# # Reordering of work on four engines around the attention head, the attention-to-FFN hand-over and the expert pipeline, with the final expert sums folded into the output turn

A Trainium2 kernel in raw Bass, reviewed for correctness before it was run.

## The reference

~~~python
import numpy as np
import jax
import jax.numpy as jnp
def _softmax(x, axis=-1):
    return jax.nn.softmax(x, axis=axis)
def _gelu(x):
    return jax.nn.gelu(x, approximate=True)
def _silu(x):
    return jax.nn.silu(x)
def _sigmoid(x):
    return jax.nn.sigmoid(x)
def _layernorm(x, axis=-1, eps=1e-05):
    m = jnp.mean(x, axis=axis, keepdims=True)
    v = jnp.var(x, axis=axis, keepdims=True)
    return (x - m) / jnp.sqrt(v + eps)
def _scatter_add(tgt, idx, src, axis=0):
    return tgt.at[idx].add(src)
def _segment_sum(src, seg, n):
    return jax.ops.segment_sum(src, seg, n)
kernel_name = 'mk_xattn_ffn_d1_seqx_r8_773ff0'
def setup_inputs(seed: int=0):
    np.random.seed(seed)
    _w = jnp.asarray
    def _rec_inputs():
        import jax
        import jax.numpy as jnp
        _rk = jax.random.key(seed)
        x = -0.0002928 + 1 * jax.random.normal(jax.random.fold_in(_rk, 1), (8, 128, 128), jnp.float32)
        _lenS = 128 - jax.random.randint(jax.random.fold_in(_rk, 7), (8,), 0, max(1, 128 // 4) + 1, jnp.int32)
        _lenS2 = 128 - jax.random.randint(jax.random.fold_in(_rk, 8), (8,), 0, max(1, 128 // 4) + 1, jnp.int32)
        _ctx_1024P = jax.random.normal(jax.random.fold_in(_rk, 11), (8, 16, 128), jnp.float32)
        _ctx_1024c = jax.random.dirichlet(jax.random.fold_in(_rk, 511), 0.3 * jnp.ones((16,), jnp.float32), (8, 128))
        _ctx_1024t = jnp.einsum('bsk,bkd->bsd', _ctx_1024c, _ctx_1024P)
        _ctx_1024t = _ctx_1024t * jax.lax.rsqrt(jnp.mean(jnp.square(_ctx_1024t)) + 1e-12) * 0.953939
        ctx_1024 = -1.39393e-06 + 0.999914 * (_ctx_1024t + 0.3 * jax.random.normal(jax.random.fold_in(_rk, 611), (8, 128, 128), jnp.float32))
        return (x, ctx_1024)
    x, ctx_1024 = _rec_inputs()
    def _L0_xattn_setup():
        import jax, jax.numpy as jnp
        import numpy as np
        D_MODEL = 128
        NUM_HEADS = 16
        D_K = D_MODEL // NUM_HEADS
        key = jax.random.key(seed)
        ks = jax.random.split(key, 11)
        B, S, D = (2, 256, D_MODEL)
        s = 1.0 / np.sqrt(D)
        return {'query': jax.random.normal(ks[0], (B, S, D), jnp.float32), 'key': jax.random.normal(ks[1], (B, S, D), jnp.float32), 'value': jax.random.normal(ks[2], (B, S, D), jnp.float32), 'Wq': jax.random.normal(ks[3], (D, D), jnp.float32) * s, 'bq': jnp.zeros((D,), jnp.float32), 'Wk': jax.random.normal(ks[4], (D, D), jnp.float32) * s, 'bk': jnp.zeros((D,), jnp.float32), 'Wv': jax.random.normal(ks[5], (D, D), jnp.float32) * s, 'bv': jnp.zeros((D,), jnp.float32), 'Wo': jax.random.normal(ks[6], (D, D), jnp.float32) * s, 'bo': jnp.zeros((D,), jnp.float32)}
    _L0_xattn_all = _L0_xattn_setup()
    _L0_xattn_in = {k: v for k, v in _L0_xattn_all.items() if k in ('Wq', 'bq', 'Wk', 'bk', 'Wv', 'bv', 'Wo', 'bo')}
    del _L0_xattn_all
    def _L0_ffn_setup():
        import jax, jax.numpy as jnp
        import numpy as np
        E = 8
        K = 2
        C = 128
        F = 256
        EPS = 1e-05
        key = jax.random.key(seed)
        ks = jax.random.split(key, 6)
        x = jax.random.normal(ks[0], (2, 128, C), dtype=jnp.float32)
        ln_gamma = 1.0 + 0.02 * jax.random.normal(ks[1], (C,), dtype=jnp.float32)
        ln_beta = 0.02 * jax.random.normal(ks[2], (C,), dtype=jnp.float32)
        gate_w = jax.random.normal(ks[3], (E, C), dtype=jnp.float32) / np.sqrt(C)
        w1 = jax.random.normal(ks[4], (E, F, C), dtype=jnp.float32) / np.sqrt(C)
        w2 = jax.random.normal(ks[5], (E, C, F), dtype=jnp.float32) / np.sqrt(F)
        return {'x': x, 'ln_gamma': ln_gamma, 'ln_beta': ln_beta, 'gate_w': gate_w, 'w1': w1, 'w2': w2}
    _L0_ffn_all = _L0_ffn_setup()
    _L0_ffn_in = {k: v for k, v in _L0_ffn_all.items() if k in ('ln_gamma', 'ln_beta', 'gate_w', 'w1', 'w2')}
    del _L0_ffn_all
    return {'x': x, 'ctx_1024': ctx_1024, 'L0_xattn_Wq': _L0_xattn_in['Wq'], 'L0_xattn_bq': _L0_xattn_in['bq'], 'L0_xattn_Wk': _L0_xattn_in['Wk'], 'L0_xattn_bk': _L0_xattn_in['bk'], 'L0_xattn_Wv': _L0_xattn_in['Wv'], 'L0_xattn_bv': _L0_xattn_in['bv'], 'L0_xattn_Wo': _L0_xattn_in['Wo'], 'L0_xattn_bo': _L0_xattn_in['bo'], 'L0_ffn_ln_gamma': _L0_ffn_in['ln_gamma'], 'L0_ffn_ln_beta': _L0_ffn_in['ln_beta'], 'L0_ffn_gate_w': _L0_ffn_in['gate_w'], 'L0_ffn_w1': _L0_ffn_in['w1'], 'L0_ffn_w2': _L0_ffn_in['w2']}
def reference(x, ctx_1024, L0_xattn_Wq, L0_xattn_bq, L0_xattn_Wk, L0_xattn_bk, L0_xattn_Wv, L0_xattn_bv, L0_xattn_Wo, L0_xattn_bo, L0_ffn_ln_gamma, L0_ffn_ln_beta, L0_ffn_gate_w, L0_ffn_w1, L0_ffn_w2):
    import jax
    import jax.numpy as jnp
    def _L0_xattn_ref(query, key, value, Wq, bq, Wk, bk, Wv, bv, Wo, bo):
        import jax, jax.numpy as jnp
        import numpy as np
        D_MODEL = 128
        NUM_HEADS = 16
        D_K = D_MODEL // NUM_HEADS
        B, S, D = query.shape
        H, Dk = (NUM_HEADS, D_K)
        q = (query @ Wq + bq).reshape(B, S, H, Dk).transpose(0, 2, 1, 3)
        k = (key @ Wk + bk).reshape(B, S, H, Dk).transpose(0, 2, 1, 3)
        v = (value @ Wv + bv).reshape(B, S, H, Dk).transpose(0, 2, 1, 3)
        scores = jnp.einsum('bhqd,bhkd->bhqk', q, k) / jnp.sqrt(jnp.float32(Dk))
        attn = jax.nn.softmax(scores, axis=-1)
        out = jnp.einsum('bhqk,bhkd->bhqd', attn, v)
        out = out.transpose(0, 2, 1, 3).reshape(B, S, D)
        return out @ Wo + bo
    def _L0_ffn_ref(x, ln_gamma, ln_beta, gate_w, w1, w2):
        import jax, jax.numpy as jnp
        import numpy as np
        E = 8
        K = 2
        C = 128
        F = 256
        EPS = 1e-05
        B, T, Cc = x.shape
        xf = x.reshape(-1, Cc)
        mu = jnp.mean(xf, axis=-1, keepdims=True)
        var = jnp.var(xf, axis=-1, keepdims=True)
        rn = (xf - mu) * jax.lax.rsqrt(var + EPS) * ln_gamma + ln_beta
        logits = rn @ gate_w.T
        probs = jax.nn.softmax(logits, axis=-1)
        rw, sel = jax.lax.top_k(probs, K)
        comb = jnp.sum(jax.nn.one_hot(sel, E, dtype=xf.dtype) * rw[..., None], axis=1)
        h = jax.nn.gelu(jnp.einsum('nc,efc->enf', xf, w1), approximate=False)
        y = jnp.einsum('enf,ecf->enc', h, w2)
        out = jnp.einsum('enc,ne->nc', y, comb)
        return out.reshape(B, T, Cc)
    x = x + _L0_xattn_ref(_layernorm(x, axis=-1), ctx_1024, ctx_1024, L0_xattn_Wq, L0_xattn_bq, L0_xattn_Wk, L0_xattn_bk, L0_xattn_Wv, L0_xattn_bv, L0_xattn_Wo, L0_xattn_bo)
    x = x + _L0_ffn_ref(_layernorm(x, axis=-1), L0_ffn_ln_gamma, L0_ffn_ln_beta, L0_ffn_gate_w, L0_ffn_w1, L0_ffn_w2)
    return x
_drawn_inputs = setup_inputs
def setup_inputs(seed=0):
    import zlib
    import numpy as np
    out = dict(_drawn_inputs(seed))
    spreads = {'L0_xattn_bq': (0.0, 0.1),
     'L0_xattn_bk': (0.0, 2.0),
     'L0_xattn_bv': (0.0, 0.1),
     'L0_xattn_bo': (0.0, 0.1)}
    factors = {'L0_ffn_ln_gamma': 25.774, 'L0_ffn_ln_beta': 17.638}
    for name, (base, spread) in spreads.items():
        noise = np.random.default_rng([zlib.crc32(name.encode()), seed]).standard_normal(out[name].shape)
        drawn = base * np.exp(spread * noise) if base else spread * noise
        out[name] = jnp.asarray(drawn.astype(out[name].dtype))
    for name, factor in factors.items():
        out[name] = (out[name] * factor).astype(out[name].dtype)
    return out
~~~

## The kernel before

This version passed the check below.

Parts that the change does not touch are left out, as marked.

~~~python
from contextlib import ExitStack
import concourse.bass as bass
from concourse import mybir
F32 = mybir.dt.float32
F32R = mybir.dt.float32r
BF16 = mybir.dt.bfloat16
I32 = mybir.dt.int32
ALU = mybir.AluOpType
ACT = mybir.ActivationFunctionType
AX_X = mybir.AxisListType.X
P = 128
B, S, D = 8, 128, 128
H, DK = 16, 8
G = H // 2
E, F = 8, 256
FH = F // P
EPS = 1e-5
POOL_HI, POOL_MID = 2, 4
SEGS = 6
K_SEG_PART = (0, 1, 2, 0, 1, 0)
Q_SEG_PART = (0, 0, 0, 1, 1, 2)
VW = DK + 1
WIN = 128
VCOLS = H * VW + WIN - VW
HALF = 4
CH = 2
CB = B // CH
N = CB * S
UNITS = E * CH
def build(nc, x, ctxT, pack_k, pack_v, row, w1T, w2T, ones, comb_d, out):
    with ExitStack() as ctx:
        def sb(name, shape, dt=F32):
            return ctx.enter_context(nc.sbuf_tensor(name, shape, dt))
        def sem(name):
            return ctx.enter_context(nc.semaphore(name))
# ... lines 36 to 98 left out
        ps = ctx.enter_context(nc.psum_tensor("ps", [P, 8, 512], F32))
# ... lines 100 to 166 left out
        GATE_STEPS, GATE_EXP = 14, 7
        @block.sync
        def _(sp):
            x_v = x.rearrange("b s d -> s b d")
            for h in range(2):
# ... lines 172 to 177 left out
                if h == 0:
                    sp.dma_start(pv[:, :], pack_v).then_inc(in_pv, 16)
                    sp.dma_start(rw[:, :], row.broadcast_to([P, 2 * D + E * E])).then_inc(in_rw, 16)
            sp.dma_start(w1_raw[:, :, :], w1T.rearrange("e c f -> c e f")).then_inc(w1_in, 16)
            def segments(part, res, seg_part, h, hi, rst, lo, fill, done, others=(), wants=(0, 1, 2)):
                for want in wants:
                    s_ready = (hi, rst, lo)[want]
# ... lines 185 to 220 left out
            for ch in range(CH):
# ... lines 222 to 224 left out
                for pair in range(E // 2):
# ... lines 226 to 229 left out
                    sp.dma_start(cb[:, a, :].rearrange("p e n -> p (e n)"),
                                 src.broadcast_to([P, 2 * N])).then_inc(cb_in, 16)
                    sp.wait_ge(cb_in, 16 * (n + 1))
            out_v = out.rearrange("b s d -> s b d")
            for ch in range(CH):
                sp.wait_ge(acc_done, ch + 1)
                sp.dma_start(out_v[:, CB * ch:CB * (ch + 1), :], x_all[:, CB * ch:CB * (ch + 1), :]).then_inc(out_done, 16)
            sp.wait_ge(out_done, 16 * CH)
        @block.gpsimd
        def _(pool):
            steps = [0]
            def chained(ins, t=None):
                steps[0] += 1
                ins.then_inc(pool_step, 1)
                pool.wait_ge(pool_step, steps[0])
            for i, value in enumerate((EPS, -0.5, -1.0)):
                nc.gpsimd.memset(consts[:, i, :], value).then_inc(filled_c, 1)
            pool.wait_ge(filled_c, 3)
            nc.gpsimd.memset(q_res[:, :, 0:HALF, :].bitcast(I32), 0).then_inc(filled_q, 1)
            def inv_root(w, var, count):
# ... lines 250 to 254 left out
            def root1(h):
                pool.wait_ge(mv1_done, HALF * (h + 1))
                inv_root(half1(rs1, h), mv1[:, HALF * h:HALF * (h + 1), 1], chained).then_inc(rstd1_done, 1)
            root1(0)
            nc.gpsimd.memset(v_res[:, 0:HALF, :], 1.0).then_inc(filled_v, 1)
            nc.gpsimd.memset(k_res[:, :, HALF:B, :].bitcast(I32), 0).then_inc(filled_k, 1)
            pool.wait_ge(filled_k, 2)
            for j in range(2):
                nc.gpsimd.dma_start(k_res[64 * j + 6:64 * j + 8, :, :, :], ones).then_inc(in_kones, 16)
            root1(1)
            for s, part_ready in ((POOL_HI, hi_done[1]), (POOL_MID, mid_done[1])):
                pool.wait_ge(part_ready, 1)
                nc.gpsimd.dma_start(q_res[s:P:DK, :, 0:HALF, :].rearrange("p g b n -> p g (b n)"),
                                    q_part[:, Q_SEG_PART[s], 0:HALF * S]).then_inc(stack_qp, 16)
            nc.gpsimd.memset(q_res[:, :, HALF:B, :].bitcast(I32), 0).then_inc(filled_q, 1)
            nc.gpsimd.memset(v_res[:, HALF:B, :], 1.0).then_inc(filled_v, 1)
            nc.gpsimd.memset(ones_mat[:, :], 1.0).then_inc(filled_1, 1)
            pool.wait_ge(xn_done, B)
            pool.wait_ge(in_rw, 16)
            nc.gpsimd.tensor_tensor(x_all[:, :, :], x_all[:, :, :],
                                    bo_sb.rearrange("p (o d) -> p o d", o=1).broadcast_to([P, B, D]),
                                    ALU.add).then_inc(xb_done, 1)
            nc.gpsimd.memset(y_T[:, :, :], 0.0).then_inc(filled_y, 1)
            def split(hi, lo, raw, n, done):
                nc.gpsimd.tensor_copy(hi, raw).then_inc(wh_done, 1)
                pool.wait_ge(wh_done, n)
                nc.gpsimd.tensor_tensor(lo, raw, hi, ALU.subtract).then_inc(done, 1)
            def split1(e):
                split(w1_hi[:, e, :], w1_lo[:, e, :], w1_raw[:, e, :], e + 1, w1_done)
            def split2(e):
                a = bass.ds(e, 1)
                split(w2_hi[:, a, :, :], w2_lo[:, a, :, :], w2_raw[:, a, :, :], e + (E + 1), w2_done)
            pool.wait_ge(w1_in, 16)
            for e in range(E):
                split1(e)
            pool.wait_ge(w2_in, 16)
            for e in range(E // 2):
                split2(e)
            base = steps[0]
            CHAIN2 = 3
            def root2(t, c):
                u = c % 2
                b = both(t, c)
                pool.wait_ge(mv2_done, b + 1)
                k = [0]
                def count(ins):
                    k[0] += 1
                    ins.then_inc(pool_step, 1)
                    pool.wait_ge(pool_step, b * CHAIN2 + (base + k[0]))
                count(inv_root(rs2[u], mv2[u][:, 1:2], count))
                count(nc.gpsimd.tensor_tensor(rs2[u][:, 2, :], mv2[u][:, 0:1], consts[:, 2, 0:1], ALU.mult))
                nc.gpsimd.tensor_tensor(rs2[u][:, 3, :], rs2[u][:, 2, :], rs2[u][:, 1, :], ALU.mult)\
                    .then_inc(rstd2_done, 1)
                assert k[0] == CHAIN2, k[0]
            def x_lo(t, c):
                b = both(t, c)
                pool.wait_ge(xT_sb, b + 1)
                nc.gpsimd.tensor_tensor(xf_lo[:, bass.ds(b * S, S)], xf_T[:, bass.ds(b * S, S)], xf_hi[:, bass.ds(b * S, S)],
                                        ALU.subtract).then_inc(xlo_done, 1)
            def root3(b0, b1):
                pool.wait_ge(mv3_done, b1)
                inv_root(rs3[:, :, b0:b1], mv3[:, b0:b1, 1], chained).then_inc(rstd3_done, 1)
            last = B // 2 - 1
            root2(0, 0)
            with pool.Fori(0, B // 4) as t:
                for c in range(1, 3):
                    root2(t, c)
                    split2(2 * t + (c + E // 2 - 1))
                    x_lo(t, c - 1)
            steps[0] = base + (B // 2 + 1) * CHAIN2
            root3(0, CB)
            base += 1
            root2(last, -1)
            x_lo(last, -2)
            root2(last, 0)
            x_lo(last, -1)
            root2(last, 1)
            steps[0] = base + B * CHAIN2
            x_lo(last, 0)
            root3(CB, B - 1)
            root3(B - 1, B)
            x_lo(last, 1)
            def add_up(t, u, ch):
                k = 2 * t + u
                pool.wait_ge(yw_done, k + 1)
                after(pool, yT_done, k)
                nc.gpsimd.tensor_tensor(y_T[:, ch, :], y_w[u][:, :], y_T[:, ch, :], ALU.add).then_inc(yT_done, 1)
            pool.wait_ge(filled_y, 1)
            for u in range(2):
                add_up(0, u, 0)
            for ch in range(CH):
                with pool.Fori(max(1, E // 2 * ch), E // 2 * (ch + 1)) as t:
                    for u in range(2):
                        add_up(t, u, ch)
        @block.scalar
        def _(act):
            def hi_part(n, bank, bias, part, h):
                act.wait_ge(proj_done[n], 1)
                nc.scalar.activation(part[:, 0, HALF * S * h:HALF * S * (h + 1)], ps[:, bank, :], ACT.Identity,
                                     bias=bias).then_inc(hi_done[n], 1)
            def mid_part(n, part, h):
                act.wait_ge(rest_done[n], 1)
                nc.scalar.activation(part[:, 1, HALF * S * h:HALF * S * (h + 1)], rest[:, n, :],
                                     ACT.Identity).then_inc(mid_done[n], 1)
            def xnT_copy(h):
                act.wait_ge(xnT_done, h + 1)
                nc.scalar.activation(xn_T[:, HALF * S * h:HALF * S * (h + 1)], ps[:, 1 + 4 * h, :],
                                     ACT.Identity).then_inc(xnT_sb, 1)
            act.wait_ge(filled_c, 1)
            nc.scalar.activation(warm[:, :], consts[:, 0, 0:1], ACT.Exp).then_inc(warm_done, 1)
            act.wait_ge(in_pk, 16)
            hi_part(0, 0, bk_sb, k_part, 0)
            xnT_copy(0)
            mid_part(0, k_part, 0)
            hi_part(1, 2, bq_sb, q_part, 0)
            mid_part(1, q_part, 0)
            def exps(t, c, h):
                b = both(t, c)
                act.wait_ge(t_done, 2 * b + h + 1)
# ... lines 374 to 376 left out
            def second_norm(t, c):
                b = both(t, c)
                act.wait_ge(rstd2_done, b + 1)
                nc.scalar.activation(xf[c % 2][:, :], x_all[:, b, :], ACT.Identity, scale=rs2[c % 2][:, 1, :],
                                     bias=rs2[c % 2][:, 3, :]).then_inc(xf_done, 1)
            def rows_out(t, c):
                b = both(t, c)
# ... lines 384 to 386 left out
            def oT_copy(t, c):
                b = both(t, c)
                act.wait_ge(oT_done, b + 1)
                nc.scalar.activation(o_T[c % 2][:, :], ps_oT, ACT.Identity).then_inc(oT_sb, 1)
            def x_T(t, c):
                b = both(t, c)
                act.wait_ge(xT_done, b + 1)
                nc.scalar.activation(xf_hi[:, bass.ds(b * S, S)], ps_xT, ACT.Identity).then_inc(xhi_done, 1)
                nc.scalar.activation(xf_T[:, bass.ds(b * S, S)], ps_xT, ACT.Identity).then_inc(xT_sb, 1)
            def k_copy(t, c, h):
                after(act, t_done, 2 * (both(t, c) - 2) + h + 1)
                a = slice(4 * h, 4 * h + 4)
                nc.scalar.activation(k_st[c % 2][:, a, :], k_res[:, a, both(t, c), :], ACT.Identity)\
                    .then_inc(kst_done, 1)
            def exp_gate(ch):
                a = slice(CB * ch, CB * (ch + 1))
                act.wait_ge(gate_step, GATE_STEPS * ch + GATE_EXP)
                nc.scalar.activation(pr[:, a, :], lg[:, 0, a, :], ACT.Exp).then_inc(lexp_done, 1)
            hi_part(2, 4, bk_sb, k_part, 1)
            act.wait_ge(stack_k[0], 16 * SEGS)
            act.wait_ge(in_kones, 32)
            k_copy(0, 0, 0)
            k_copy(0, 0, 1)
            xnT_copy(1)
            mid_part(2, k_part, 1)
            k_copy(0, 1, 0)
            k_copy(0, 1, 1)
            hi_part(3, 5, bq_sb, q_part, 1)
            rows_out(0, 0)
            def step(t, c, b):
                if b == B - 1:
                    exp_gate(0)
                exps(t, c, 0)
                if b + 1 < B:
                    rows_out(t, c + 1)
                if b == 0:
                    mid_part(3, q_part, 1)
                if b + 2 < B:
                    if b == 1:
                        act.wait_ge(stack_k[1], 16 * SEGS)
                    k_copy(t, c + 2, 0)
                if b >= 2:
                    second_norm(t, c - 2)
                exps(t, c, 1)
                if b >= 1:
                    oT_copy(t, c - 1)
                if b + 2 < B:
                    k_copy(t, c + 2, 1)
                if b >= 2:
                    x_T(t, c - 2)
            attention_steps(step)(act)
            last = B // 2 - 1
            nc.scalar.activation(warm[:, :], consts[:, 0, 0:1], ACT.Gelu).then_inc(warm_done, 1)
            second_norm(last, 0)
            x_T(last, 0)
            oT_copy(last, 1)
            def gelu(t, u):
                k = 2 * t + u
                act.wait_ge(f1_done, k + 1)
                after(act, hlo_done, k - 1)
                nc.scalar.activation(h_sb[u][:, :, :], ps[:, 2 * u:2 * u + 2, :], ACT.Gelu).then_inc(gelu_done, 1)
            def high(t, u):
                k = 2 * t + u
                act.wait_ge(gelu_done, k + 1)
                after(act, f2_done, k - 1)
                nc.scalar.activation(h_hi[u][:, :, :], h_sb[u][:, :, :], ACT.Copy).then_inc(hhi_done, 1)
            gelu(0, 0)
            high(0, 0)
            second_norm(last, 1)
            gelu(0, 1)
            x_T(last, 1)
            high(0, 1)
            for u in range(2):
                gelu(1, u)
                high(1, u)
            exp_gate(1)
            nc.scalar.activation(warm[:, :], consts[:, 0, 0:1], ACT.Gelu).then_inc(warm_done, 1)
            with act.Fori(2, UNITS // 2) as t:
                for u in range(2):
                    gelu(t, u)
                    high(t, u)
        @block.vector
        def _(dve):
# ... lines 470 to 473 left out
                    nc.vector.bn_stats(stats1[:, b, :], x_all[:, b, :]).then_inc(st1_done, 1)
                for b in range(HALF * h, HALF * (h + 1)):
                    dve.wait_ge(st1_done, b + 1)
                    nc.vector.bn_aggr(mv1[:, b, :], stats1[:, b, :]).then_inc(mv1_done, 1)
            def normal(h):
                dve.wait_ge(rstd1_done, h + 1)
                for b in range(HALF * h, HALF * (h + 1)):
                    nc.vector.tensor_scalar(xn[:, b, :], x_all[:, b, :], mv1[:, b, 0:1], rs1[:, 1, b:b + 1],
                                            ALU.subtract, ALU.mult).then_inc(xn_done, 1)
            def parts(n, bank, bias, part, h):
                dve.wait_ge(hi_done[n], 1)
                a = slice(HALF * S * h, HALF * S * (h + 1))
                nc.vector.scalar_tensor_tensor(out=rest[:, n, :], in0=ps[:, bank, :], scalar=bias,
                                               in1=part[:, 0, a], op0=ALU.add, op1=ALU.subtract)\
                    .then_inc(rest_done[n], 1)
                dve.wait_ge(mid_done[n], 1)
                nc.vector.tensor_tensor(part[:, 2, a], rest[:, n, :], part[:, 1, a], ALU.subtract)\
                    .then_inc(lo_done[n], 1)
            def values(h):
                dve.wait_ge(vproj_done, h + 1)
                dve.wait_ge(filled_v, h + 1)
                dve.wait_ge(in_rw, 16)
                nc.vector.tensor_tensor(
                    v_res[:, HALF * h:HALF * (h + 1), 0:H * VW].rearrange("p b (h e) -> p b h e", e=VW)[:, :, :, 0:DK],
                    ps[:, 3 + 4 * h, :].rearrange("p (b h d) -> p b h d", b=HALF, d=DK),
                    bv_sb.rearrange("p (o h d) -> p o h d", o=1, d=DK).broadcast_to([P, HALF, H, DK]),
                    ALU.add).then_inc(v_done, 1)
            def q_copy(t, c, h):
                after(dve, t_done, 2 * (both(t, c) - 2) + h + 1)
                a = slice(4 * h, 4 * h + 4)
                nc.vector.tensor_copy(q_st[c % 2][:, a, :], q_res[:, a, both(t, c), :]).then_inc(qst_done, 1)
            stats(0)
            normal(0)
            parts(0, 0, bk_sb, k_part, 0)
            stats(1)
            dve.wait_ge(in_pk, 16)
            nc.vector.tensor_copy(id_bf[:, :], id_sb).then_inc(id_ready, 1)
            parts(1, 2, bq_sb, q_part, 0)
            normal(1)
            values(0)
            parts(2, 4, bk_sb, k_part, 1)
            nc.vector.tensor_scalar(gb[:, 0, :], gate_sb, gam_sb, None, ALU.mult).then_inc(gb_done, 1)
            nc.vector.tensor_scalar(gb[:, 1, :], gate_sb, bet_sb, None, ALU.mult).then_inc(gb_done, 1)
            dve.wait_ge(stack_q[0], 16 * (SEGS - 2))
            dve.wait_ge(stack_qp, 16 * 2)
            for c in range(2):
                for h in range(2):
                    q_copy(0, c, h)
            def maxima(t, c, h, banks=ps_s):
                b = both(t, c)
                dve.wait_ge(s_done, 2 * b + h + 1)
                after(dve, nm_done, b - 1)
                nc.vector.tensor_reduce(mx[c % 2][:, :, 4 * h:4 * h + 4], banks, AX_X, ALU.max)\
                    .then_inc(max_done, 1)
            def minus(t, c):
                b = both(t, c)
                u = c % 2
                dve.wait_ge(max_done, 2 * b + 2)
                after(dve, nmT_done, b - 1)
                nc.vector.tensor_scalar(nm[u][:, :, 0, :], mx[u][:, :, :], -1.0, None, ALU.mult).then_inc(nmh_done, 1)
                dve.wait_ge(nmh_done, b + 1)
                nc.vector.scalar_tensor_tensor(out=nm[u][:, :, 1, :], in0=mx[u][:, :, :], scalar=-1.0,
                                               in1=nm[u][:, :, 0, :], op0=ALU.mult, op1=ALU.subtract)\
                    .then_inc(nm_done, 1)
            def norm(t, c):
# ... lines 539 to 541 left out
                after(dve, on_done, b)
                nc.vector.reciprocal(rden[:, :, :], acc[:, :, :, DK]).then_inc(rden_done, 1)
                dve.wait_ge(rden_done, b + 1)
                nc.vector.tensor_tensor(
# ... lines 546 to 548 left out
            def residual(t, c):
# ... lines 550 to 552 left out
                if c < 2 and isinstance(t, int):
                    dve.wait_ge(xb_done, 1)
                nc.vector.tensor_tensor(x_all[:, b, :], ps_op, x_all[:, b, :], ALU.add).then_inc(x1_done, 1)
            def stats_x1(t, c):
                b = both(t, c)
# ... lines 558 to 573 left out
            steps = [0]
            def chained(ins):
                steps[0] += 1
                ins.then_inc(gate_step, 1)
                dve.wait_ge(gate_step, steps[0])
            def over_e(a):
                return a.rearrange("p (b o) -> p b o", o=1).broadcast_to([P, CB, E])
            def over_b(a):
                return a.rearrange("p (o e) -> p o e", o=1).broadcast_to([P, CB, E])
            def gate_logits(ch):
                a = slice(CB * ch, CB * (ch + 1))
                dve.wait_ge(mv3_done, CB * (ch + 1))
                dve.wait_ge(lg_mm, ch + 1)
                chained(nc.vector.tensor_tensor(lg[:, 1, a, :], mv3[:, a, 0:1].broadcast_to([P, CB, E]),
                                                over_b(ps_gs[:, 0:E]), ALU.mult))
                chained(nc.vector.tensor_tensor(lg[:, 2, a, :], ps_lg.rearrange("p (b e) -> p b e", e=E)[:, a, :],
                                                lg[:, 1, a, :], ALU.subtract))
                dve.wait_ge(rstd3_done, 1 + 2 * ch)
                chained(nc.vector.tensor_tensor(lg[:, 1, a, :], lg[:, 2, a, :], over_e(rs3[:, 1, a]), ALU.mult))
                chained(nc.vector.tensor_tensor(lg[:, 2, a, :], lg[:, 1, a, :], over_b(ps_gs[:, E:2 * E]), ALU.add))
                chained(nc.vector.tensor_reduce(lmax[:, a], lg[:, 2, a, :], AX_X, ALU.max))
                chained(nc.vector.tensor_tensor(lg[:, 3, a, :], lg[:, 2, a, :], over_e(lmax[:, a]), ALU.subtract))
                chained(nc.vector.tensor_copy(lg[:, 0, a, :], lg[:, 3, a, :]))
                assert steps[0] == GATE_STEPS * ch + GATE_EXP
            def gate_weights(ch):
                a = slice(CB * ch, CB * (ch + 1))
                dve.wait_ge(lexp_done, ch + 1)
                chained(nc.vector.tensor_reduce(lsum[:, a], pr[:, a, :], AX_X, ALU.add))
                chained(nc.vector.reciprocal(lrec[:, a], lsum[:, a]))
                chained(nc.vector.tensor_tensor(lg[:, 1, a, :], pr[:, a, :], over_e(lrec[:, a]), ALU.mult))
                prob_e = lg[:, 1, a, :]
                mine = prob_e.rearrange("p b (e o) -> p b e o", o=1).broadcast_to([P, CB, E, E])
                their = prob_e.rearrange("p b (o e) -> p b o e", o=1).broadcast_to([P, CB, E, E])
                nc.vector.tensor_tensor(rk[:, 0, a, :, :], their, mine, ALU.is_gt).then_inc(gate_step, 1)
                steps[0] += 1
                chained(nc.vector.tensor_tensor(rk[:, 1, a, :, :], their, mine, ALU.is_equal))
                low_b = low_sb.rearrange("p (o n) -> p o n", o=1).broadcast_to([P, CB, E * E])
                eq = rk[:, 1, a, :, :].rearrange("p b a c -> p b (a c)")
                gt = rk[:, 0, a, :, :].rearrange("p b a c -> p b (a c)")
                chained(nc.vector.tensor_tensor(eq, eq, low_b, ALU.mult))
                chained(nc.vector.tensor_tensor(gt, gt, eq, ALU.add))
                nc.vector.tensor_reduce(rank[:, a, :], rk[:, 0, a, :, :], AX_X, ALU.add).then_inc(rank_done, 1)
                dve.wait_ge(rank_done, ch + 1)
                nc.vector.scalar_tensor_tensor(out=comb[:, ch, :, :].rearrange("p e b -> p b e"),
                                               in0=rank[:, a, :], scalar=1.5,
                                               in1=lg[:, 1, a, :],
                                               op0=ALU.is_lt, op1=ALU.mult).then_inc(comb_done, 1)
                assert steps[0] == GATE_STEPS * (ch + 1)
            def comb_out_copy(ch):
                dve.wait_ge(cT_done, ch + 1)
                nc.vector.tensor_copy(comb_T[ch][:, :], ps_cT).then_inc(cT_sb, 1)
            maxima(0, 0, 0)
            maxima(0, 0, 1, ps_t)
            minus(0, 0)
            maxima(0, 1, 0)
            maxima(0, 1, 1)
            minus(0, 1)
            parts(3, 5, bq_sb, q_part, 1)
            values(1)
            def step(t, c, b):
                if b == B - 2:
                    aggregate(0, CB)
                if b == B - 1:
                    gate_logits(0)
                if b + 2 < B:
                    if b == 1:
                        dve.wait_ge(stack_q[1], 16 * SEGS)
                    q_copy(t, c + 2, 0)
                if b >= 1:
                    norm(t, c - 1)
                if b == B - 1:
                    gate_weights(0)
                if b + 2 < B:
                    q_copy(t, c + 2, 1)
                    maxima(t, c + 2, 0)
                if b >= 1:
                    residual(t, c - 1)
                if b + 2 < B:
                    maxima(t, c + 2, 1)
                    minus(t, c + 2)
                if b >= 1:
                    stats_x1(t, c - 1)
                if b >= 2:
                    stats_xf(t, c - 2)
            attention_steps(step)(dve)
            last = B // 2 - 1
            comb_out_copy(0)
            norm(last, 1)
            stats_xf(last, 0)
            aggregate(CB, B - 1)
            residual(last, 1)
            stats_x1(last, 1)
            def low(t, u):
                k = 2 * t + u
                dve.wait_ge(hhi_done, k + 1)
                after(dve, f2_done, k - 1)
                nc.vector.tensor_tensor(h_lo[u][:, :, :], h_sb[u][:, :, :], h_hi[u][:, :, :], ALU.subtract)\
                    .then_inc(hlo_done, 1)
            def weigh(t, u, ch):
                k = 2 * t + u
                if u == 0:
                    dve.wait_ge(cb_in, 16 * t + 16)
                dve.wait_ge(f2_done, k + 1)
                after(dve, yT_done, k - 1)
                nc.vector.tensor_tensor(y_w[u][:, :], ps[:, 4 + u, :],
                                        cb[:, bass.ds(k - E * ch, 1), :].rearrange("p e n -> p (e n)"), ALU.mult)\
                    .then_inc(yw_done, 1)
            def add_out(ch):
                dve.wait_ge(y_done, ch + 1)
                a = slice(CB * ch, CB * (ch + 1))
                nc.vector.tensor_tensor(x_all[:, a, :], ps_y.rearrange("p (b d) -> p b d", d=D), x_all[:, a, :],
                                        ALU.add).then_inc(acc_done, 1)
            low(0, 0)
            stats_xf(last, 1)
            aggregate(B - 1, B)
            low(0, 1)
            gate_logits(1)
            low(1, 0)
            weigh(0, 0, 0)
            low(1, 1)
            weigh(0, 1, 0)
            low(2, 0)
            weigh(1, 0, 0)
            gate_weights(1)
            low(2, 1)
            weigh(1, 1, 0)
            comb_out_copy(1)
            low(3, 0)
            weigh(2, 0, 0)
            low(3, 1)
            weigh(2, 1, 0)
            low(4, 0)
            weigh(3, 0, 0)
            low(4, 1)
            weigh(3, 1, 0)
            low(5, 0)
            weigh(4, 0, 1)
            low(5, 1)
            weigh(4, 1, 1)
            add_out(0)
            with dve.Fori(6, UNITS // 2) as t:
                for u in range(2):
                    low(t, u)
                    weigh(t - 1, u, 1)
            for u in range(2):
                weigh(UNITS // 2 - 1, u, 1)
            add_out(1)
        @block.tensor
        def _(pe):
            def proj(n, bank, w, src, h):
                nc.tensor.matmul(ps[:, bank, :], w, src[:, HALF * S * h:HALF * S * (h + 1)],
                                 start=True, stop=True).then_inc(proj_done[n], 1)
            def turn(h):
                for b in range(HALF * h, HALF * (h + 1)):
                    pe.wait_ge(xn_done, b + 1)
                    i = b % HALF
                    last = nc.tensor.transpose(ps[:, 1 + 4 * h, 128 * i:128 * i + 128], xn[:, b, :], id_sb)
                last.then_inc(xnT_done, 1)
            def vproj(h):
                for b in range(HALF * h, HALF * (h + 1)):
                    i = b % HALF
                    last = nc.tensor.matmul(ps[:, 3 + 4 * h, 128 * i:128 * i + 128], ctx_T[:, S * b:S * b + S],
                                            wv_sb, start=True, stop=True)
                last.then_inc(vproj_done, 1)
            pe.wait_ge(in_pk, 16)
            pe.wait_ge(in_ctx[0], 16)
            proj(0, 0, wk_sb, ctx_T, 0)
            turn(0)
            pe.wait_ge(in_pv, 16)
            vproj(0)
            pe.wait_ge(xnT_sb, 1)
            proj(1, 2, wq_sb, xn_T, 0)
            pe.wait_ge(in_ctx[1], 16)
            proj(2, 4, wk_sb, ctx_T, 1)
            vproj(1)
            turn(1)
            pe.wait_ge(xnT_sb, 2)
            proj(3, 5, wq_sb, xn_T, 1)
            def rows64(j):
                return slice(64 * j, 64 * j + 64)
            def scores(t, c, h, banks=ps_s):
                b = both(t, c)
# ... lines 756 to 760 left out
                for i in range(4):
                    for j in range(2):
                        last = nc.tensor.matmul(banks[:, j, i, :], q_st[u][rows64(j), 4 * h + i, :],
                                                k_st[u][rows64(j), 4 * h + i, :], start=True, stop=True)
                last.then_inc(s_done, 1)
# ... lines 766 to 794 left out
            def out_T(t, c):
                b = both(t, c)
                pe.wait_ge(on_done, b + 1)
                after(pe, x1_done, b)
                nc.tensor.transpose(ps_oT, o_n[c % 2][:, :], id_sb).then_inc(oT_done, 1)
            def out_proj(t, c):
                pe.wait_ge(oT_sb, both(t, c) + 1)
                nc.tensor.matmul(ps_op, o_T[c % 2][:, :], wo_sb, start=True, stop=True).then_inc(op_done, 1)
            def turn_x(t, c, ahead):
                pe.wait_ge(xf_done, both(t, c) + 1)
                pe.wait_ge(x1_done, both(t, c) + ahead)
                nc.tensor.transpose(ps_xT, xf[c % 2][:, :], id_sb).then_inc(xT_done, 1)
            def gate_products(b0, b1):
                if b0 == 0:
                    pe.wait_ge(nmT_sb, B)
# ... lines 810 to 812 left out
                for b in range(b0, b1):
                    pe.wait_ge(xT_sb, b + 1)
                    last = nc.tensor.matmul(ps_lg[:, E * b:E * b + E], xf_T[:, S * b:S * b + S], gb[:, 0, :],
                                            start=True, stop=True)
                return last
            def comb_turn(ch):
                pe.wait_ge(comb_done, ch + 1)
                nc.tensor.transpose(ps_cT, comb[:, ch, :, :].rearrange("p e b -> p (e b)"), id_sb)\
                    .then_inc(cT_done, 1)
# ... lines 822 to 828 left out
            def step(t, c, b):
# ... lines 830 to 844 left out
                if b == B - 2:
                    gate_products(0, CB).then_inc(lg_mm, 1)
                products(t, c, 0, 4, between)
                if b == B - 1:
# ... lines 849 to 852 left out
            def first(k):
                ch, e = divmod(k, E)
                pe.wait_ge(w1_done, e + 1)
                after(pe, gelu_done, k - 1)
                a = slice(N * ch, N * (ch + 1))
                for fh in range(FH):
                    w = slice(P * fh, P * fh + P)
                    for i, (l, r) in enumerate(((w1_lo, xf_hi), (w1_hi, xf_lo), (w1_hi, xf_hi))):
                        last = nc.tensor.matmul(ps[:, 2 * (k % 2) + fh, :], l[:, e, w], r[:, a],
                                                start=(i == 0), stop=(i == 2))
                last.then_inc(f1_done, 1)
            def second(k):
                ch, e = divmod(k, E)
                u = k % 2
                pe.wait_ge(w2_done, e + 1)
                pe.wait_ge(hlo_done, k + 1)
                after(pe, yw_done, k - 1)
                for fh in range(FH):
                    for i, (l, r) in enumerate(((w2_hi, h_hi), (w2_lo, h_hi), (w2_hi, h_lo))):
                        last = nc.tensor.matmul(ps[:, 4 + u, :], l[:, e, fh, :], r[u][:, fh, :],
                                                start=(fh == 0 and i == 0), stop=(fh == FH - 1 and i == 2))
                last.then_inc(f2_done, 1)
            def out_turn(ch):
                pe.wait_ge(yT_done, E * (ch + 1))
                after(pe, acc_done, ch)
                for i in range(CB):
                    last = nc.tensor.transpose(ps_y[:, D * i:D * i + D], y_T[:, ch, S * i:S * i + S], id_sb)
                last.then_inc(y_done, 1)
            last = B // 2 - 1
            products(last, 1, 1)
            turn_x(last, 0, 1)
            pe.wait_ge(max_done, 2 * B)
            pe.wait_ge(xlo_done, CB)
            first(0)
            pe.wait_ge(xT_sb, B - 1)
            out_T(last, 1)
            pe.wait_ge(cT_sb, 1)
            gate_products(CB, B - 1)
            out_proj(last, 1)
            first(1)
            first(2)
            turn_x(last, 1, 1)
            gate_products(B - 1, B).then_inc(lg_mm, 1)
            pe.wait_ge(on_done, B)
            pe.wait_ge(xT_sb, B)
            for k in range(UNITS):
                second(k)
                if k == 4:
                    comb_turn(1)
                if k + 3 == E:
                    pe.wait_ge(xlo_done, B)
                if k + 3 < UNITS:
                    first(k + 3)
                if k == E + 1:
                    out_turn(0)
            out_turn(1)
def kernel(**inputs):
    import ml_dtypes
    import numpy as np
    import concourse.bacc as bacc
    from concourse.bass_utils import run_bass_kernel_spmd as run
    a = {k: np.asarray(v) for k, v in inputs.items()}
    head_major = lambda w: w.reshape(w.shape[0], G, 2, DK).transpose(0, 2, 3, 1).reshape(w.shape[0], D)
# ... lines 916 to 931 left out
    args = {k: nc.dram_tensor(f"in_{k}", v.shape, mybir.dt.from_np(v.dtype), kind="ExternalInput").ap()
            for k, v in arrays.items()}
    comb_d = nc.dram_tensor("comb_T_dram", (CH, CB * E, S), F32, kind="Internal").ap()
    out = nc.dram_tensor("out", (B, S, D), F32, kind="ExternalOutput").ap()
# ... lines 936 to 939 left out
~~~

## The change

The change shortens the critical path by moving independent work off places where an engine stands waiting. Gate logits, gate weights, the `turn_x(last, 0, ...)` transpose and the first query copies are issued at better moments, and `gate_weights` is cut into three stages spread between expert steps. The last two weighted expert outputs are no longer added by the Pool engine. The PE sums them with `y_T` in PSUM while it turns the result with an identity matmul.

~~~diff
--- before.py
+++ after.py
@@ -317,10 +317,10 @@
             last = B // 2 - 1
             root2(0, 0)
             with pool.Fori(0, B // 4) as t:
                 for c in range(1, 3):
+                    split2(2 * t + (c + E // 2 - 1))
                     root2(t, c)
-                    split2(2 * t + (c + E // 2 - 1))
                     x_lo(t, c - 1)
             steps[0] = base + (B // 2 + 1) * CHAIN2
             root3(0, CB)
             base += 1
@@ -341,10 +341,10 @@
                 nc.gpsimd.tensor_tensor(y_T[:, ch, :], y_w[u][:, :], y_T[:, ch, :], ALU.add).then_inc(yT_done, 1)
             pool.wait_ge(filled_y, 1)
             for u in range(2):
                 add_up(0, u, 0)
-            for ch in range(CH):
-                with pool.Fori(max(1, E // 2 * ch), E // 2 * (ch + 1)) as t:
+            for t0, t1, ch in ((1, E // 2, 0), (E // 2, UNITS // 2 - 1, 1)):
+                with pool.Fori(t0, t1) as t:
                     for u in range(2):
                         add_up(t, u, ch)
         @block.scalar
         def _(act):
@@ -413,11 +413,11 @@
             k_copy(0, 1, 1)
             hi_part(3, 5, bq_sb, q_part, 1)
             rows_out(0, 0)
             def step(t, c, b):
+                exps(t, c, 0)
                 if b == B - 1:
                     exp_gate(0)
-                exps(t, c, 0)
                 if b + 1 < B:
                     rows_out(t, c + 1)
                 if b == 0:
                     mid_part(3, q_part, 1)
@@ -437,9 +437,8 @@
             attention_steps(step)(act)
             last = B // 2 - 1
             nc.scalar.activation(warm[:, :], consts[:, 0, 0:1], ACT.Gelu).then_inc(warm_done, 1)
             second_norm(last, 0)
-            x_T(last, 0)
             oT_copy(last, 1)
             def gelu(t, u):
                 k = 2 * t + u
                 act.wait_ge(f1_done, k + 1)
@@ -450,8 +449,9 @@
                 act.wait_ge(gelu_done, k + 1)
                 after(act, f2_done, k - 1)
                 nc.scalar.activation(h_hi[u][:, :, :], h_sb[u][:, :, :], ACT.Copy).then_inc(hhi_done, 1)
             gelu(0, 0)
+            x_T(last, 0)
             high(0, 0)
             second_norm(last, 1)
             gelu(0, 1)
             x_T(last, 1)
@@ -479,15 +479,17 @@
                 dve.wait_ge(rstd1_done, h + 1)
                 for b in range(HALF * h, HALF * (h + 1)):
                     nc.vector.tensor_scalar(xn[:, b, :], x_all[:, b, :], mv1[:, b, 0:1], rs1[:, 1, b:b + 1],
                                             ALU.subtract, ALU.mult).then_inc(xn_done, 1)
-            def parts(n, bank, bias, part, h):
+            def second_part(n, bank, bias, part, h):
                 dve.wait_ge(hi_done[n], 1)
                 a = slice(HALF * S * h, HALF * S * (h + 1))
                 nc.vector.scalar_tensor_tensor(out=rest[:, n, :], in0=ps[:, bank, :], scalar=bias,
                                                in1=part[:, 0, a], op0=ALU.add, op1=ALU.subtract)\
                     .then_inc(rest_done[n], 1)
+            def third_part(n, part, h):
                 dve.wait_ge(mid_done[n], 1)
+                a = slice(HALF * S * h, HALF * S * (h + 1))
                 nc.vector.tensor_tensor(part[:, 2, a], rest[:, n, :], part[:, 1, a], ALU.subtract)\
                     .then_inc(lo_done[n], 1)
             def values(h):
                 dve.wait_ge(vproj_done, h + 1)
@@ -503,23 +505,27 @@
                 a = slice(4 * h, 4 * h + 4)
                 nc.vector.tensor_copy(q_st[c % 2][:, a, :], q_res[:, a, both(t, c), :]).then_inc(qst_done, 1)
             stats(0)
             normal(0)
-            parts(0, 0, bk_sb, k_part, 0)
+            second_part(0, 0, bk_sb, k_part, 0)
+            third_part(0, k_part, 0)
             stats(1)
             dve.wait_ge(in_pk, 16)
             nc.vector.tensor_copy(id_bf[:, :], id_sb).then_inc(id_ready, 1)
-            parts(1, 2, bq_sb, q_part, 0)
+            second_part(1, 2, bq_sb, q_part, 0)
+            third_part(1, q_part, 0)
             normal(1)
             values(0)
-            parts(2, 4, bk_sb, k_part, 1)
+            second_part(2, 4, bk_sb, k_part, 1)
+            dve.wait_ge(stack_q[0], 16 * (SEGS - 2))
+            dve.wait_ge(stack_qp, 16 * 2)
+            q_copy(0, 0, 0)
+            q_copy(0, 0, 1)
+            third_part(2, k_part, 1)
+            q_copy(0, 1, 0)
+            q_copy(0, 1, 1)
             nc.vector.tensor_scalar(gb[:, 0, :], gate_sb, gam_sb, None, ALU.mult).then_inc(gb_done, 1)
             nc.vector.tensor_scalar(gb[:, 1, :], gate_sb, bet_sb, None, ALU.mult).then_inc(gb_done, 1)
-            dve.wait_ge(stack_q[0], 16 * (SEGS - 2))
-            dve.wait_ge(stack_qp, 16 * 2)
-            for c in range(2):
-                for h in range(2):
-                    q_copy(0, c, h)
             def maxima(t, c, h, banks=ps_s):
                 b = both(t, c)
                 dve.wait_ge(s_done, 2 * b + h + 1)
                 after(dve, nm_done, b - 1)
@@ -594,32 +600,34 @@
                 chained(nc.vector.tensor_reduce(lmax[:, a], lg[:, 2, a, :], AX_X, ALU.max))
                 chained(nc.vector.tensor_tensor(lg[:, 3, a, :], lg[:, 2, a, :], over_e(lmax[:, a]), ALU.subtract))
                 chained(nc.vector.tensor_copy(lg[:, 0, a, :], lg[:, 3, a, :]))
                 assert steps[0] == GATE_STEPS * ch + GATE_EXP
-            def gate_weights(ch):
+            def gate_weights(ch, stage):
                 a = slice(CB * ch, CB * (ch + 1))
-                dve.wait_ge(lexp_done, ch + 1)
-                chained(nc.vector.tensor_reduce(lsum[:, a], pr[:, a, :], AX_X, ALU.add))
-                chained(nc.vector.reciprocal(lrec[:, a], lsum[:, a]))
-                chained(nc.vector.tensor_tensor(lg[:, 1, a, :], pr[:, a, :], over_e(lrec[:, a]), ALU.mult))
                 prob_e = lg[:, 1, a, :]
-                mine = prob_e.rearrange("p b (e o) -> p b e o", o=1).broadcast_to([P, CB, E, E])
-                their = prob_e.rearrange("p b (o e) -> p b o e", o=1).broadcast_to([P, CB, E, E])
-                nc.vector.tensor_tensor(rk[:, 0, a, :, :], their, mine, ALU.is_gt).then_inc(gate_step, 1)
-                steps[0] += 1
-                chained(nc.vector.tensor_tensor(rk[:, 1, a, :, :], their, mine, ALU.is_equal))
-                low_b = low_sb.rearrange("p (o n) -> p o n", o=1).broadcast_to([P, CB, E * E])
                 eq = rk[:, 1, a, :, :].rearrange("p b a c -> p b (a c)")
                 gt = rk[:, 0, a, :, :].rearrange("p b a c -> p b (a c)")
-                chained(nc.vector.tensor_tensor(eq, eq, low_b, ALU.mult))
-                chained(nc.vector.tensor_tensor(gt, gt, eq, ALU.add))
-                nc.vector.tensor_reduce(rank[:, a, :], rk[:, 0, a, :, :], AX_X, ALU.add).then_inc(rank_done, 1)
-                dve.wait_ge(rank_done, ch + 1)
-                nc.vector.scalar_tensor_tensor(out=comb[:, ch, :, :].rearrange("p e b -> p b e"),
-                                               in0=rank[:, a, :], scalar=1.5,
-                                               in1=lg[:, 1, a, :],
-                                               op0=ALU.is_lt, op1=ALU.mult).then_inc(comb_done, 1)
-                assert steps[0] == GATE_STEPS * (ch + 1)
+                if stage == 0:
+                    dve.wait_ge(lexp_done, ch + 1)
+                    chained(nc.vector.tensor_reduce(lsum[:, a], pr[:, a, :], AX_X, ALU.add))
+                    chained(nc.vector.reciprocal(lrec[:, a], lsum[:, a]))
+                    chained(nc.vector.tensor_tensor(prob_e, pr[:, a, :], over_e(lrec[:, a]), ALU.mult))
+                if stage == 1:
+                    mine = prob_e.rearrange("p b (e o) -> p b e o", o=1).broadcast_to([P, CB, E, E])
+                    their = prob_e.rearrange("p b (o e) -> p b o e", o=1).broadcast_to([P, CB, E, E])
+                    nc.vector.tensor_tensor(rk[:, 0, a, :, :], their, mine, ALU.is_gt).then_inc(gate_step, 1)
+                    steps[0] += 1
+                    chained(nc.vector.tensor_tensor(rk[:, 1, a, :, :], their, mine, ALU.is_equal))
+                    low_b = low_sb.rearrange("p (o n) -> p o n", o=1).broadcast_to([P, CB, E * E])
+                    chained(nc.vector.tensor_tensor(eq, eq, low_b, ALU.mult))
+                if stage == 2:
+                    chained(nc.vector.tensor_tensor(gt, gt, eq, ALU.add))
+                    nc.vector.tensor_reduce(rank[:, a, :], rk[:, 0, a, :, :], AX_X, ALU.add).then_inc(rank_done, 1)
+                    dve.wait_ge(rank_done, ch + 1)
+                    nc.vector.scalar_tensor_tensor(out=comb[:, ch, :, :].rearrange("p e b -> p b e"),
+                                                   in0=rank[:, a, :], scalar=1.5, in1=prob_e,
+                                                   op0=ALU.is_lt, op1=ALU.mult).then_inc(comb_done, 1)
+                    assert steps[0] == GATE_STEPS * (ch + 1)
             def comb_out_copy(ch):
                 dve.wait_ge(cT_done, ch + 1)
                 nc.vector.tensor_copy(comb_T[ch][:, :], ps_cT).then_inc(cT_sb, 1)
             maxima(0, 0, 0)
@@ -627,28 +635,30 @@
             minus(0, 0)
             maxima(0, 1, 0)
             maxima(0, 1, 1)
             minus(0, 1)
-            parts(3, 5, bq_sb, q_part, 1)
+            second_part(3, 5, bq_sb, q_part, 1)
+            third_part(3, q_part, 1)
             values(1)
             def step(t, c, b):
                 if b == B - 2:
                     aggregate(0, CB)
-                if b == B - 1:
-                    gate_logits(0)
                 if b + 2 < B:
                     if b == 1:
                         dve.wait_ge(stack_q[1], 16 * SEGS)
                     q_copy(t, c + 2, 0)
                 if b >= 1:
                     norm(t, c - 1)
                 if b == B - 1:
-                    gate_weights(0)
+                    for stage in range(3):
+                        gate_weights(0, stage)
                 if b + 2 < B:
                     q_copy(t, c + 2, 1)
                     maxima(t, c + 2, 0)
                 if b >= 1:
                     residual(t, c - 1)
+                if b == B - 2:
+                    gate_logits(0)
                 if b + 2 < B:
                     maxima(t, c + 2, 1)
                     minus(t, c + 2)
                 if b >= 1:
@@ -687,35 +697,20 @@
             stats_xf(last, 1)
             aggregate(B - 1, B)
             low(0, 1)
             gate_logits(1)
-            low(1, 0)
-            weigh(0, 0, 0)
-            low(1, 1)
-            weigh(0, 1, 0)
-            low(2, 0)
-            weigh(1, 0, 0)
-            gate_weights(1)
-            low(2, 1)
-            weigh(1, 1, 0)
-            comb_out_copy(1)
-            low(3, 0)
-            weigh(2, 0, 0)
-            low(3, 1)
-            weigh(2, 1, 0)
-            low(4, 0)
-            weigh(3, 0, 0)
-            low(4, 1)
-            weigh(3, 1, 0)
-            low(5, 0)
-            weigh(4, 0, 1)
-            low(5, 1)
-            weigh(4, 1, 1)
+            for k in range(2, 12):
+                weigh(k // 2 - 1, k % 2, (k - 2) // E)
+                low(k // 2, k % 2)
+                if k in (5, 6, 7):
+                    gate_weights(1, k - 5)
+                if k == 8:
+                    comb_out_copy(1)
             add_out(0)
             with dve.Fori(6, UNITS // 2) as t:
                 for u in range(2):
+                    weigh(t - 1, u, 1)
                     low(t, u)
-                    weigh(t - 1, u, 1)
             for u in range(2):
                 weigh(UNITS // 2 - 1, u, 1)
             add_out(1)
         @block.tensor
@@ -738,12 +733,12 @@
             pe.wait_ge(in_pk, 16)
             pe.wait_ge(in_ctx[0], 16)
             proj(0, 0, wk_sb, ctx_T, 0)
             turn(0)
+            pe.wait_ge(xnT_sb, 1)
+            proj(1, 2, wq_sb, xn_T, 0)
             pe.wait_ge(in_pv, 16)
             vproj(0)
-            pe.wait_ge(xnT_sb, 1)
-            proj(1, 2, wq_sb, xn_T, 0)
             pe.wait_ge(in_ctx[1], 16)
             proj(2, 4, wk_sb, ctx_T, 1)
             vproj(1)
             turn(1)
@@ -872,33 +867,40 @@
                         last = nc.tensor.matmul(ps[:, 4 + u, :], l[:, e, fh, :], r[u][:, fh, :],
                                                 start=(fh == 0 and i == 0), stop=(fh == FH - 1 and i == 2))
                 last.then_inc(f2_done, 1)
             def out_turn(ch):
-                pe.wait_ge(yT_done, E * (ch + 1))
+                pe.wait_ge(yT_done, min(E * (ch + 1), UNITS - 2))
                 after(pe, acc_done, ch)
+                parts = [y_T[:, ch, :]]
+                if ch == CH - 1:
+                    pe.wait_ge(yw_done, UNITS)
+                    parts += [y_w[0], y_w[1]]
                 for i in range(CB):
-                    last = nc.tensor.transpose(ps_y[:, D * i:D * i + D], y_T[:, ch, S * i:S * i + S], id_sb)
+                    for n, part in enumerate(parts):
+                        last = nc.tensor.matmul(ps_y[:, D * i:D * i + D], part[:, S * i:S * i + S], id_sb,
+                                                start=(n == 0), stop=(n == len(parts) - 1))
                 last.then_inc(y_done, 1)
             last = B // 2 - 1
             products(last, 1, 1)
-            turn_x(last, 0, 1)
             pe.wait_ge(max_done, 2 * B)
             pe.wait_ge(xlo_done, CB)
             first(0)
-            pe.wait_ge(xT_sb, B - 1)
+            pe.wait_ge(xT_sb, B - 2)
             out_T(last, 1)
             pe.wait_ge(cT_sb, 1)
-            gate_products(CB, B - 1)
+            gate_products(CB, B - 2)
             out_proj(last, 1)
             first(1)
+            turn_x(last, 0, 2)
             first(2)
+            pe.wait_ge(xT_sb, B - 1)
             turn_x(last, 1, 1)
-            gate_products(B - 1, B).then_inc(lg_mm, 1)
             pe.wait_ge(on_done, B)
-            pe.wait_ge(xT_sb, B)
             for k in range(UNITS):
                 second(k)
-                if k == 4:
+                if k == 0:
+                    gate_products(B - 2, B).then_inc(lg_mm, 1)
+                if k == 5:
                     comb_turn(1)
                 if k + 3 == E:
                     pe.wait_ge(xlo_done, B)
                 if k + 3 < UNITS:
~~~

## The check

The check is the build for the chip, then a run in the instruction-level simulator with its race detector on. The run must end, and the outputs must be finite and agree with the reference within bounds. The ways it can end:

A. it passes
B. a data race: two accesses to the same memory (SBUF, PSUM or DRAM) that nothing orders, a PSUM bank conflict among them
C. a semaphore race: a wait that different increments can meet, or an increment or clear that is not ordered with a wait and can change what the wait sees
D. deadlock or hang: instructions wait on each other for ever, whether the build finds the cycle, the simulator stops, or the run times out
E. NaN or inf turns up in an output or on the way
F. wrong values: finite, but they differ from the reference by more than the check allows
G. a read of memory that was never written or still holds another tile's data, or an access out of bounds
H. the build refuses the kernel: no space, an operand or instruction that the hardware rules do not allow, or a check of the builder such as low-precision accumulation
I. the chip stops the program with an error

## The review, before the run

`both(t, c)` is read as 2t + c, and `after` as a wait that vanishes for counts at or below zero.

**Output turn.** Pool now runs t = 1..3 for ch 0 and t = 4..6 for ch 1, plus k = 0 and 1, so `yT_done` ends at 14. `out_turn(1)` waits for min(16, 14) = 14 and for `yw_done` 16.
- `weigh(14)` waits `yT_done` >= 13 and `weigh(15)` waits 14. Both are reachable, and add_ups 12 and 13 have read `y_w` by then.
- Nothing overwrites `y_w` afterwards.
- `matmul(ps_y, part, id_sb)` gives part.T @ I, the same layout as the transpose.
- Each i finishes its start/stop group before the next i clears the bank's bits. By the Trainium skill's PSUM page, a start clears bits and not data, so finished columns survive.
- `after(pe, acc_done, ch)` protects `ps_y` on the second turn.

**PE tail and shared banks.** `ps_oT`, `ps_op` and `ps_xT` appear to share a bank.
- `out_T(7)` now waits `xT_sb` 6, which is right because `turn_x(6)` has not been issued yet.
- `turn_x(last, 0, 2)` follows `out_proj(7)` and waits `x1_done` 8, so `residual(7)` has read `ps_op`.
- `turn_x(last, 1, 1)` follows `xT_sb` 7, so `ps_xT` has been read.

The explicit `xT_sb` B wait before the loop is gone. `second(0)` writes bank 4 while `x_T(7)` may still read `ps_xT`. `gate_products(B - 2, B)` then waits `xT_sb` 8 before `second(1)` writes bank 5.
- This is safe if `ps_xT` is in bank 5 or 7 and unsafe if it is in bank 4.
- The retained `on_done` wait points to `acc` in bank 4.

This place deserves the least trust, because the layout is not shown.

**Cycles in the tail.**
- ACT runs second_norm(6), oT_copy(7), gelu(0), x_T(6), high(0), second_norm(7), gelu(1), x_T(7).
- PE runs first(0), out_T(7), out_proj(7), first(1), turn_x(6), first(2), turn_x(7).
- DVE reaches residual(7) before low(0), so `x1_done` 8 does not depend on high(0). No cycle appears.
- `gate_logits(1)` needs `lg_mm` 2, which is issued after `second(0)`. That needs `hlo_done` 1, and low(0) comes earlier.

**DVE expert loop.** For k = 2..11 it runs weigh(k-2), then low(k).
- `low(k)` already waits `f2_done` >= k-1, the same count that `weigh(k-2)` needs.
- `second(k)` needs `hlo_done` k+1 and `yw_done` k-1, both available.
- `comb_turn(1)` comes after second(5). `gate_weights(1, 2)` comes after weigh(5) and low(7), which need first(7), issued at PE k = 4.
- `comb_out_copy(1)` precedes weigh(8), which waits `cb_in` 80.
- `add_out(0)` needs out_turn(0) at k = 9, after weigh(7). All are reachable.

**Gate for ch 0.**
- `gate_logits(0)` in step 6 follows `aggregate(0, CB)`. Pool's `root3(0, CB)` comes before root2(5), so it does not need stats_x1(5).
- `lg_mm` 1 comes from the same PE step, after all eight `nmT_sb`.
- `exp_gate(0)` after `exps(7, 0)` needs only step 6 results. `out_proj(6)` already lies behind both halves of exps(7), so no loop closes.
- The `gate_step` count is still 7 + 7, so both asserts hold.

**Head.**
- `third_part(2)` now stands behind the `stack_q[0]` and `stack_qp` waits. This hangs only if SP waits `lo_done[2]` before finishing the first query half, an unlikely order given that part 1 precedes part 2.
- `proj(1)` now precedes the `in_pv` wait, so `wq_sb` must be in pack_k. `bq_sb` is used after `in_pk` alone, which suggests it is.
- `qst_done` order is unchanged. `gb` moves later but its product still has to wait for it.

**Pool.** `split2` before `root2` keeps the `wh_done`, `w2_done` and `pool_step` sequences.

**Numerics.** The last two terms are summed in fp32 PSUM instead of on Pool, a rounding-level change. Gate arithmetic is unchanged.

Chances: A 86, B 5, C 1, D 3, E 1, F 1, G 2, H 1, I 0.

Forecast: A

## The result

The version passed the check.

## An earlier try

An earlier version of this change failed with a data race:

~~~text
PsumBankConflict: PSUM bank conflict (core 0): PE WRITE(ps) and the earlier Activation READ(ps) both use PSUM bank 7, partitions 0-31, and nothing orders them: the earlier instruction is Activation instruction #77 and engine PE is only synchronized with Activation instructions through #75. Two engines may not access one 2048-byte PSUM bank within the same 32-partition quadrant at the same time, reads included and whether or not their bytes overlap (here partitions 0-127 on Activation and 0-127 on PE): the bank is one single-ported RAM per partition and the hardware does not arbitrate. On trn2 the NEFF runs to completion and NRT reports TRAINIUM_NC_ERROR_TYPE_PSUM_COLLISION (NRT_EXEC_COMPLETED_WITH_ERR, code 1004), a colliding read can return corrupted data and a colliding Activation or DVE write is mostly dropped; measured for every pairing of a PE write, an Activation read or write and a DVE read or write in one block, clean across quadrants and across banks. Order the two with a semaphore wait, or put them on different banks. (neuron-cc's scheduler fences such pairs, in a pass concourse does not run; Tile serializes the accesses to each PSUM bank.)
[cut]
~~~

From that version to this one:

~~~diff
--- before.py
+++ after.py
@@ -878,18 +878,19 @@
                     for n, part in enumerate(parts):
                         last = nc.tensor.matmul(ps_y[:, D * i:D * i + D], part[:, S * i:S * i + S], id_sb,
                                                 start=(n == 0), stop=(n == len(parts) - 1))
                 last.then_inc(y_done, 1)
             last = B // 2 - 1
             products(last, 1, 1)
             pe.wait_ge(max_done, 2 * B)
             pe.wait_ge(xlo_done, CB)
             first(0)
+            pe.wait_ge(xT_sb, B - 2)
             out_T(last, 1)
             pe.wait_ge(cT_sb, 1)
             gate_products(CB, B - 2)
             out_proj(last, 1)
             first(1)
             turn_x(last, 0, 2)
             first(2)
             pe.wait_ge(xT_sb, B - 1)
             turn_x(last, 1, 1)
~~~

## Which parts matter

Each of these was run through the same check:

- the change without its part at lines 321 to 419 (from `root2(t, c)`) of the kernel before: failed with a data race ("RaceCondition: Single-core race (core 0) / READ(y_T) without proper synchronization with prior op WRITE(y_T) which is Pool instruction #117, but this READ is only synchronized with Pool instructions through #116. / Prior Instruction I-485 :  PL TensorTensor wait:S[yT_done]>=R[Pool_tmp_479] out=[dt.float32@y_T_set+512:[[1024, 128], [1, 512]]] in=[dt.float32@y_w0_set:[[512, 128], [1, 512]], dt.float32@y_T_set+512:[[1024, 128], [1, 512]]] op=AluOpType.add  update:S[yT_done]++1")
- the change without its part at lines 742 to 900 (from `pe.wait_ge(in_pv, 16)`) of the kernel before: deadlocked ("DeadlockException: Deadlock detected! / simulate(): machine quiescent with 25 timeline(s) still parked — deadlock: /   core 0 I-1156: parked on SemWait { wait: SyncWait { sync_type: semaphore, id: 168, ant_name: Some("op_done"), wait_mode: sem_ge_imm, wait_value: Some(8), wait_reg: None }, receive_overhead_ns: 11 }")

## Why

Two places carry this change, as far as the runs show. In each, a wait on one engine has to agree with the order or the loop bounds on another.

**The wait before `out_T(last, 1)`.** The PE now runs `first(0)`, then `pe.wait_ge(xT_sb, B - 2)`, then `out_T(last, 1)`. With B = 8 the wait is for 6, so both copies of `x_T` for b = 5 have read `ps_xT`. The earlier try differs only in lacking this line. It failed with a PE write against an Activation read in PSUM bank 7.

Up to the next `xT_sb` waits, inside `gate_products(CB, B - 2)`, the only write after `first(0)` is `out_T`. The first gate product comes next and waits only for `xT_sb` 5, so the order alone does not rule it out. The likeliest reading is `out_T` writing `ps_oT` while ACT still read `ps_xT` in the same bank. The bank layout is in lines left out, so this pairing is inferred.

**Why 6 and not 7.** ACT now runs `oT_copy(last, 1)`, `gelu(0, 0)`, then `x_T(last, 0)`. The run that kept the old PE part deadlocked, with one instruction parked on `op_done` at 8.
- In the old PE order `pe.wait_ge(xT_sb, B - 1)` stands before `out_T(last, 1)`, and `out_proj(last, 1)` comes later still.
- In the new ACT order `oT_copy(last, 1)` stands before `x_T(last, 0)`.
- So the PE waits for the 7th `xT_sb`, which `x_T(last, 0)` gives. ACT stands earlier, at `oT_copy(last, 1)`, waiting for the 8th `oT_done`, which `out_T(last, 1)` gives.
- The 8th `op_done` comes from `out_proj(last, 1)`, so the parked waiter is a victim of that cycle.

The old PE part would also have met `pe.wait_ge(yT_done, E * (ch + 1))`, which is 16 against 14 increments. The park on `op_done` shows that this run stopped before that point.

**The output turn and Pool's loop bounds.** Pool adds k = 0, 1, then t = 1..3 and t = 4..6, which makes 14 increments of `yT_done`. `out_turn(1)` waits for `min(E * (ch + 1), UNITS - 2)` = 14 and `yw_done` = 16, and sums `y_T`, `y_w[0]` and `y_w[1]` in PSUM.

The run with the old Pool and ACT part raced on `y_T`. A Pool add from `y_w0` was not covered by the PE's wait. The wait for 14 covers k = 0..13, so the next add is k = 14 with u = 0, which fits `y_w0`. Even if ordered, adds 14 and 15 would have been counted twice, once by Pool and once by the PE (not run).

**Other places.**
- `turn_x(last, 0, 2)` waits `x1_done` 8, so `residual(last, 1)` has read `ps_op`. With `ahead` = 1 that read could still be in flight, which is a conflict if the two share a bank (not run).
- The dropped `pe.wait_ge(xT_sb, B)` is partly replaced by the wait inside `gate_products(B - 2, B)`, after `second(0)`. `second(0)` writes bank 4. The bank 7 report fits `ps_xT` lying elsewhere, and the pass shows no conflict there.
- `gate_step` still makes 7 + 7 steps per half, as the retained asserts require.

**Not settled.** The two runs each took out several edits together. They do not show that the `exp_gate` move, the `split2` move or the earlier `proj(1, ...)` is needed by anything else, nor how each would fare alone. The DVE reordering was never left out in a run.

## On a chip

The Trainium skill's PSUM page reports, as measured, that a start clears `has_written` bits and not data, so the finished columns of `ps_y` should survive the later groups on a chip too. Whether a chip's fp32 matmul with `id_sb` carries `y_T` and `y_w` through as exactly as the simulator's is left open; nothing shown settles it. No run on a chip is shown.

## The review in hindsight

The forecast of A was right. Two steps decided it: matching Pool's 14 `yT_done` increments to `min(16, 14)` with `yw_done` 16, and the line "`out_T(7)` now waits `xT_sb` 6, which is right because `turn_x(6)` has not been issued yet." The runs show both places to be load-bearing.

That line is right but terse. With `turn_x(6)` not yet issued, 6 covers every copy out of `ps_xT` so far, and a larger count would hang. It does not spell out why a wait is needed there, although the review had just suggested that `ps_oT`, `ps_op` and `ps_xT` share a bank. Spelled out, the need is that `out_T(last, 1)` must wait for ACT's copies of b = 5, which is most likely the conflict the earlier try met.

The least trust went instead to bank 4 and the dropped `xT_sb` B wait, which caused no fault. The review said that this depended on a layout not shown.

The tail orders listed under "Cycles in the tail" were the right ones to compare. The deadlock with the old PE part comes from that same pairing of ACT and PE orders.

## What to carry to other kernels

When a copy is moved later on one engine, recompute every wait on its semaphore on the other engines. Here the old PE order with its old count deadlocked, and leaving the wait out gave a PSUM bank conflict. `turn_x(last, 0, ...)` moved behind `out_T(last, 1)`, and the count had to name the last copy whose `turn_x` the PE had already issued. When the final terms of a sum move to another engine, change the producer's loop bounds and the consumer's wait together. Here the new wait with the old bounds raced, and the old wait would have asked for 16 of 14 increments, though the run with it stopped earlier for another reason. Check PSUM waits by bank and quadrant, not by the tile that is read, as the Trainium skill's PSUM page advises.
